# A change to a kernel

A Trainium2 kernel in raw Bass for eight cores. Each change is traced through the code before it is run; then its result is given, and at the end why.

## The inputs

From the reference program:

~~~python
kernel_name = 'mk_seq_postln_d1_jaxref_1024_d17573'
def setup_inputs(seed: int = 0):
    np.random.seed(seed)
    _w = jnp.asarray
    def _L0_attn_setup():
        import math
        import jax, jax.numpy as jnp
        import numpy as np
        DIM = 1024
        HID = 2048
        QKD = 128
        GSZ = 256
        NUM_BUCKETS = 32
        MAX_DIST = 128
        def _rel_pos_bias(rel_emb):
            pos = jnp.arange(GSZ)
            n = -(pos[None, :] - pos[:, None])
            nb = NUM_BUCKETS // 2
            ret = (n < 0).astype(jnp.int32) * nb
            n = jnp.abs(n)
            max_exact = nb // 2
            is_small = n < max_exact
            val_large = max_exact + (jnp.log(jnp.maximum(n, 1).astype(jnp.float32) / max_exact) / math.log(MAX_DIST / max_exact) * (nb - max_exact)).astype(jnp.int32)
            val_large = jnp.minimum(val_large, nb - 1)
            bucket = ret + jnp.where(is_small, n, val_large)
            return rel_emb[bucket, 0] * QKD ** 0.5
        key = jax.random.key(seed)
        ks = jax.random.split(key, 10)
        return {'x': jax.random.normal(ks[0], (4, 4096, DIM), dtype=jnp.float32), 'norm_g': jnp.ones((DIM,), jnp.float32), 'norm_b': jnp.zeros((DIM,), jnp.float32), 'W_h': 0.02 * jax.random.normal(ks[1], (DIM, HID * 2), jnp.float32), 'b_h': jnp.zeros((HID * 2,), jnp.float32), 'W_qk': 0.02 * jax.random.normal(ks[2], (DIM, QKD), jnp.float32), 'b_qk': jnp.zeros((QKD,), jnp.float32), 'qk_gamma': 1.0 + 0.02 * jax.random.normal(ks[3], (4, QKD), jnp.float32), 'qk_beta': jnp.zeros((4, QKD), jnp.float32), 'rel_emb': 0.02 * jax.random.normal(ks[4], (NUM_BUCKETS, 1), jnp.float32), 'W_o': 0.02 * jax.random.normal(ks[5], (HID, DIM), jnp.float32), 'b_o': jnp.zeros((DIM,), jnp.float32)}
    _L0_attn_in = _L0_attn_setup()
    def _L0_ffn_setup():
        import jax, jax.numpy as jnp
        import numpy as np
        HIDDEN = 1024
        INTER = 4096
        key = jax.random.key(seed)
        k1, k2, k3, k4, k5 = jax.random.split(key, 5)
        hidden_states = jax.random.normal(k1, (4, 2048, HIDDEN), dtype=jnp.float32)
        W1 = jax.random.normal(k2, (HIDDEN, INTER), dtype=jnp.float32) * (1.0 / np.sqrt(HIDDEN))
        b1 = jax.random.normal(k3, (INTER,), dtype=jnp.float32) * 0.02
        W2 = jax.random.normal(k4, (INTER, HIDDEN), dtype=jnp.float32) * (1.0 / np.sqrt(INTER))
        b2 = jax.random.normal(k5, (HIDDEN,), dtype=jnp.float32) * 0.02
        return {'hidden_states': hidden_states, 'W1': W1, 'b1': b1, 'W2': W2, 'b2': b2}
    _L0_ffn_in = _L0_ffn_setup()
    _d = {
        "L0_attn_x": _L0_attn_in["x"],
        "L0_attn_norm_g": _L0_attn_in["norm_g"],
        "L0_attn_norm_b": _L0_attn_in["norm_b"],
        "L0_attn_W_h": _L0_attn_in["W_h"],
        "L0_attn_b_h": _L0_attn_in["b_h"],
        "L0_attn_W_qk": _L0_attn_in["W_qk"],
        "L0_attn_b_qk": _L0_attn_in["b_qk"],
        "L0_attn_qk_gamma": _L0_attn_in["qk_gamma"],
        "L0_attn_qk_beta": _L0_attn_in["qk_beta"],
        "L0_attn_rel_emb": _L0_attn_in["rel_emb"],
        "L0_attn_W_o": _L0_attn_in["W_o"],
        "L0_attn_b_o": _L0_attn_in["b_o"],
        "L0_ffn_W1": _L0_ffn_in["W1"],
        "L0_ffn_b1": _L0_ffn_in["b1"],
        "L0_ffn_W2": _L0_ffn_in["W2"],
        "L0_ffn_b2": _L0_ffn_in["b2"],
    }
    _x0 = _d["L0_attn_x"]
    _d["L0_attn_x"] = jax.random.normal(jax.random.fold_in(jax.random.key(seed), 1), (8, 4096, 1024), dtype=_x0.dtype)
    del _x0
    return _d
~~~

## The kernel

This version passes the check below. Parts that the changes do not touch are left out, as marked.

~~~python
import numpy as np
import ml_dtypes
import concourse.bass as bass
import concourse.mybir as mybir
from concourse.bass_utils import run_bass_kernel_spmd
F32 = mybir.dt.float32
BF16 = mybir.dt.bfloat16
AF = mybir.ActivationFunctionType
ALU = mybir.AluOpType
DM = 1024
HID = 2048
QKD = 128
GSZ = 256
NTOK = 4096
NBUCK = 32
MAXD = 128
EPS = 1e-5
NT = 32
NB = 8
NU = 128
LAG = 8
ORDER = (6, 7, 0, 1, 2, 3, 4, 5)
def tok_tile(t):
    return 4 * ORDER[t // 4] + t % 4
P_NG, P_NB, P_BQK, P_QG, P_QB, P_BG, P_B1, P_N = 0, 8, 16, 17, 21, 25, 41, 73
def unit(u):
    if u < 32:
        return u % 8, u // 8
    return u // 4, u % 4
def v_bank(u):
    return (4, 5, 0, 1, 2, 3)[u % 6] if u < 12 else 4 + u % 2
def bias_slot(u):
    return (2, 3, 4, 5, 6, 6, 7, 7)[u] if u < 8 else u
def linkv_at(u):
    if u < 16:
        return ()
    if u < 24:
        return (2 * u - 32, 2 * u - 31)
    return (u - LAG,)
def t_slot(t):
    if t < 8:
        return (0, 0, 1, 2, 3, 4, 5, 6)[t]
    if t < 12:
        return (16, 19, 22, 25)[t - 8]
    return 16 * (t // 4) - 22 + 4 * (t % 4)
def stat_slot(t):
    return (12, 15, 18)[t - 8] if t < 11 else t_slot(t - 1)
def aff_slot(b):
    return 16 * b - 4
def qk_slot(b):
    return (10, 14)[b] if b < 2 else 16 * b
def lkt_slot(b):
    return (13, 17)[b] if b < 2 else 16 * b + 4
def pieces_before(t):
    return min(24, max(0, (t - 8) * 24 // 23))
def tiles_at(u):
    return [t for t in range(8) if t_slot(t) == u]
def block_at(slot_of, u):
    for b in range(NB):
        if slot_of(b) == u:
            return b
    return None
def build_program():
    nc = bass.Bass("TRN2", target_bir_lowering=False, dynamic_dma_scratch_size=4096)
    def din(name, shape, dtype=F32):
        return nc.dram_tensor(name, shape, dtype, kind="ExternalInput").ap()
    def dtmp(name, shape, dtype):
        return nc.dram_tensor(name, shape, dtype, kind="Internal").ap()
    x_h = din("x", [NTOK, DM])
    prm_h = din("prm", [128, P_N + 64])
    bv_h = din("bv", [128, HID])
    bo_h = din("bo", [128, DM])
    b2_h = din("b2", [128, DM])
    wv0_h = din("wv0", [4, 128, 1024])
    wv_h = din("wv", [3, 128, 4096])
    wg_h = din("wg", [4, 128, 4096])
    wqk_h = din("wqk", [128, 1024])
    wo_h = din("wo", [2, 128, 8192])
    w1_h = din("w1", [8, 128, 4096])
    w2_h = din("w2", [2, 128, 16384])
    rel_h = din("relt", [128, 512])
    out_h = nc.dram_tensor("out", [NTOK, DM], F32, kind="ExternalOutput").ap()
    v_sp = dtmp("v_sp", [NT, 128, HID], BF16)
    hd_sp = dtmp("hd_sp", [NB, 128, 1536], BF16)
    x2_sp = dtmp("x2_sp", [NTOK, DM], F32)
    x2b_sp = dtmp("x2b_sp", [NTOK, DM], BF16)
    w2_sp = dtmp("w2_sp", [2, 128, 16384], BF16)
    base = (nc.sbuf_base + 63) // 64 * 64
    def at(name, off, cols, dtype):
        return nc.alloc_sbuf_tensor_at(name, [128, cols], dtype, offset=base + off)
    nfm = at("nfm", 0, 8 * 4096, BF16)
    w1 = at("w1s", 0, 8 * 4096, BF16)
    wg = at("wgs", 65536, 4 * 4096, BF16)
    w2a = at("w2a", 65536, 16384, BF16)
    wo = at("wos", 98304, 2 * 8192, BF16)
    h1 = at("h1", 98304, 32 * 512, BF16)
    o = 131072
    biasT = at("biasT", o + 256, 512, F32)
    prm = at("prms", o + 3072, P_N + 64, F32)
    ident = prm[:, P_N:P_N + 64].bitcast(BF16)
    gs = at("gs", o + 2624, 4, F32)
    bs = at("bs", o + 2656, 4, F32)
# ... lines 103 to 140 left out
    for i in range(8):
        if i == 6:
            pb.append(nc.alloc_psum_tensor("pb6", [128, 1024], BF16))
        else:
            pb.append(nc.alloc_psum_tensor(f"pb{i}", [128, 512], F32))
    pT = pb[6]
    pT7 = pb[7][:, 0:256].bitcast(BF16)
    def sem(name):
        return nc.alloc_semaphore(name)
    def sems(name, n):
        return [nc.alloc_semaphore(f"{name}{i}") for i in range(n)]
# ... lines 152 to 156 left out
    d_bv = sems("d_bv", 4)
    d_wg = sems("d_wg", 4)
    d_wo = sems("d_wo", 2)
    d_T = sems("d_T", 2)
# ... lines 161 to 173 left out
    d_out = sems("d_out", 4)
    names = ("s_init s_initp s_zero s_wca s_wcd s_wcq s_bn s_mv s_ve s_rs s_nm s_n0 s_T s_nfa s_nfd s_aff s_vmm s_vad s_vsi s_lkv s_qk s_qks "
             "s_lk s_hd s_lkT s_lkt "
             "s_lba s_lbd s_g s_gsi s_q s_gat s_sim s_sma s_att s_wo s_xb s_pre s_x2bf s_x2f s_x2b "
             "s_w1 s_h1 s_w2 s_pr3 s_no3").split()
    S = {n: sem(n) for n in names}
    def ring(t, n):
        return t % n, t // n
    def v_buffer(w):
        if w < 16:
            return vse[:, w * 512:(w + 1) * 512]
        i = ((w // 4 - 4) % 3) * 4 + w % 4
        return vst[:, i * 512:(i + 1) * 512]
    def v_stored(q):
        i, n = ring(q - 4, 3)
        return d_vst[i], 16 * (n + 1)
    def wt(eng, s, v):
        if v > 0:
            eng.wait_ge(S[s] if isinstance(s, str) else s, v)
    def bn_half(ve, src, k, h):
        c = (k % 4) * 12 + 6 * h
        wt(ve, "s_mv", k - 3)
        ve.bn_stats(bnst[:, c:c + 6], src[:, 512 * h:512 * h + 512]).then_inc(S["s_bn"], 1)
    def bn_whole(ve, k):
        c = (k % 4) * 12
        wt(ve, "s_bn", 2 * k + 2)
        if k < 2 * NT + 8:
            wt(ve, "s_nm", k - 7)
        else:
            wt(ve, "s_no3", 2 * (k - 2 * NT - 7))
        m = (k % 8) * 2
        ve.bn_aggr(mv[:, m:m + 2], bnst[:, c:c + 12]).then_inc(S["s_mv"], 1)
    def bn_stats(ve, src, k):
        bn_half(ve, src, k, 0)
        bn_half(ve, src, k, 1)
        bn_whole(ve, k)
    def add_eps(gp, k):
        j = k % 8
        wt(gp, "s_mv", k + 1)
        gp.tensor_scalar(veps[:, j:j + 1], mv[:, 2 * j + 1:2 * j + 2], EPS, None, ALU.add).then_inc(S["s_ve"], 1)
    def power(gp, k):
        j = k % 8
        wt(gp, "s_ve", k + 1)
        gp.tensor_tensor(rstd[:, j:j + 1], veps[:, j:j + 1], mhalf[:, 0:1], ALU.pow).then_inc(S["s_rs"], 1)
    def rs_chain(gp, k):
        add_eps(gp, k)
        power(gp, k)
    def shift(gp, k):
        j = k % 8
        wt(gp, "s_rs", k + 1)
        gp.tensor_scalar(nmr[:, j:j + 1], mv[:, 2 * j:2 * j + 1], rstd[:, j:j + 1], -1.0,
                         ALU.mult, ALU.mult).then_inc(S["s_nm"], 1)
    def nfm_tok(t, c):
        b, i = divmod(t, 4)
        o_ = b * 4096 + c * 512 + i * 128
        return nfm[:, o_:o_ + 128]
    def x_tile(t):
        if t < 8:
            return xs[:, t * 1024:(t + 1) * 1024]
        i = (t - 8) % 3
        return xt[:, i * 1024:(i + 1) * 1024]
    def x_landed(eng, t):
        if t < 8:
            eng.wait_ge(d_xs[t], 16)
        else:
            i, n = ring(t - 8, 3)
            eng.wait_ge(d_x[i], 16 * (n + 1))
    def n0_tile(t):
        if t < 8:
            return n0s[:, t * 1024:(t + 1) * 1024]
        return n0[:, (t % 2) * 1024:(t % 2 + 1) * 1024]
    def emit_sync(sy):
        def load_x_first(t):
            sy.dma_start(out=x_tile(t), in_=x_h[t * 128:(t + 1) * 128, :]).then_inc(d_xs[t], 16)
        def load_bv(s):
            sy.dma_start(out=bv[:, s * 512:(s + 1) * 512],
                         in_=bv_h[:, s * 512:(s + 1) * 512]).then_inc(d_bv[s], 16)
        def load_wv_first(c):
            sy.dma_start(out=wvf[:, c * 1024:(c + 1) * 1024],
                         in_=wv0_h[c, :, :]).then_inc(d_wvf[c], 16)
        load_x_first(0)
        load_x_first(1)
        sy.dma_start(out=prm[:], in_=prm_h[:, :]).then_inc(d_prm, 16)
        load_wv_first(0)
        load_wv_first(1)
        load_x_first(2)
        load_wv_first(2)
        load_wv_first(3)
        load_x_first(3)
        load_x_first(4)
        load_bv(0)
        for t in range(5, 8):
            load_x_first(t)
        load_bv(1)
        sy.dma_start(out=wqkf[:], in_=wqk_h[:, :]).then_inc(d_wqk, 16)
        load_bv(2)
        load_bv(3)
        def load_x(t):
            i, n = ring(t - 8, 3)
            if t >= 11:
                wt(sy, "s_n0", t - 2)
            sy.dma_start(out=xt[:, i * 1024:(i + 1) * 1024], in_=x_h[t * 128:(t + 1) * 128, :]).then_inc(d_x[i], 16)
        def columns(t):
            wt(sy, "s_n0", t + 1)
            if t == 8:
                wt(sy, "s_T", 8)
            b, i = divmod(t, 4)
            dst = nfm[:, b * 4096:(b + 1) * 4096].rearrange("p (c t) -> p c t", c=8)[:, :, i * 128:(i + 1) * 128]
            sy.dma_start_transpose(out=dst, in_=n0_tile(t)).then_inc(d_T[t % 2], 16)
        def store_v(q):
            wt(sy, "s_vsi", 4 * q + 4)
            if q < 4:
                src, landed = vse[:, q * 2048:(q + 1) * 2048], d_vse
            else:
                i = (q - 4) % 3
                src, landed = vst[:, i * 2048:(i + 1) * 2048], d_vst[i]
            if q < 8:
                s, t0 = q // 2, (q % 2) * 4
                dst = bass.AP(v_sp.tensor, t0 * 128 * HID + s * 512, [[HID, 128], [128 * HID, 4], [1, 512]])
            else:
                dst = v_sp[q, :, :]
            sy.dma_start(out=dst, in_=src).then_inc(landed, 16)
        def store_h(b):
            i, n = ring(b, 2)
            wt(sy, "s_hd", b + 1)
            sy.dma_start(out=hd_sp[b, :, :], in_=hst[:, i * 1536:(i + 1) * 1536]).then_inc(d_hst[i], 16)
# ... lines 300 to 303 left out
        for u in range(0, NU + 6):
            for t in range(8, NT):
                if t_slot(t) == u:
                    columns(t)
                    if t + 3 < NT:
# ... lines 309 to 323 left out
        def load_xr(t):
            i, n = ring(t, 4)
            if n:
                wt(sy, d_x2o[i], 16 * n)
            sy.dma_start(out=xr[:, i * 1024:(i + 1) * 1024], in_=x_h[tok_tile(t) * 128:(tok_tile(t) + 1) * 128, :]).then_inc(d_xr[i], 16)
        def load_heads(b):
            i, n = ring(b, 2)
            wt(sy, d_hst[i], 16 * (ORDER[b] // 2 + 1))
            sy.dma_start(out=hring[:, i * 1536:(i + 1) * 1536], in_=hd_sp[ORDER[b], :, :]).then_inc(d_hr[i], 16)
        wt(sy, "s_vmm", NU)
        wt(sy, "s_vad", NU)
        wt(sy, "s_lkv", NU)
# ... lines 336 to 342 left out
        def store_x2(t):
            i, n = ring(t, 4)
            wt(sy, "s_x2b", t + 1)
            sy.dma_start(out=x2_sp[t * 128:(t + 1) * 128, :], in_=xr[:, i * 1024:(i + 1) * 1024]).then_inc(d_x2o[i], 16)
        def store_x2bf(t):
            i, n = ring(t, 4)
            wt(sy, "s_x2bf", t + 1)
            sy.dma_start(out=x2b_sp[t * 128:(t + 1) * 128, :],
                         in_=x2bf[:, i * 1024:(i + 1) * 1024]).then_inc(d_xbo[i], 16)
        def load_xfm(b):
            i, n = ring(b, 2)
            for k in range(4):
                wt(sy, d_xbo[k], 16 * (b + 1))
            sy.dma_start_transpose(out=xfm[:, i * 4096:(i + 1) * 4096].rearrange("p (c t) -> p c t", c=8),
                                   in_=x2b_sp[b * 512:(b + 1) * 512, :]).then_inc(d_xfm[i], 16)
        def load_w2(part, h, j):
            dst, lo, n = ((w2a, 0, 16), (w2b, 16, 8), (w2c, 24, 8))[part]
            c = lo * 512 + j * 2048
            wt(sy, d_w2p[4 * h + c // 4096], 16 * 4)
            sy.dma_start(out=dst[:, h * n * 512 + j * 2048:h * n * 512 + (j + 1) * 2048],
                         in_=w2_sp[h, :, c:c + 2048]).then_inc(d_w2[2 * part + h], 16)
        for b in range(NB):
# ... lines 365 to 368 left out
            if b + 1 < NB:
# ... lines 370 to 372 left out
                if b + 2 < NB:
                    load_heads(b + 2)
            else:
                wt(sy, "s_gat", 16 * NB)
                load_xfm(0)
# ... lines 378 to 383 left out
                    load_w2(0, 0, t % 4)
        rest = [(0, 0, 3), (2, 0, 0), (2, 0, 1), (1, 0, 0), (1, 0, 1)]
        rest += [(0, 1, 0), (0, 1, 1), (0, 1, 2), (0, 1, 3), (2, 1, 0), (2, 1, 1), (1, 1, 0), (1, 1, 1)]
        for n, (part, h, j) in enumerate(rest):
            wt(sy, "s_w1", 2 * n)
            if (part, h, j) == (1, 0, 0):
                wt(sy, "s_wo", 8 * NB)
            load_w2(part, h, j)
        for b in range(NB):
            for t in range(4 * b, 4 * b + 4):
                i = t % 4
                if b == 0:
                    wt(sy, d_x2o[i], 16 * 8)
                else:
                    wt(sy, d_out[i], 16 * b)
                sy.dma_start(out=xr[:, i * 1024:(i + 1) * 1024], in_=x2_sp[t * 128:(t + 1) * 128, :]).then_inc(d_x2r[i], 16)
            if b + 2 < NB:
                wt(sy, "s_w1", 32 * b + 32)
                load_xfm(b + 2)
            for t in range(4 * b, 4 * b + 4):
                i = t % 4
                r = tok_tile(t) * 128
                if t == NT - 1:
                    for h in range(2):
                        wt(sy, "s_no3", 2 * t + h + 1)
                        sy.dma_start(out=out_h[r:r + 128, h * 512:(h + 1) * 512],
                                     in_=xr[:, i * 1024 + h * 512:i * 1024 + (h + 1) * 512]).then_inc(d_out[i], 16)
                else:
                    wt(sy, "s_no3", 2 * t + 2)
                    sy.dma_start(out=out_h[r:r + 128, :], in_=xr[:, i * 1024:(i + 1) * 1024]).then_inc(d_out[i], 16)
        for i in range(4):
            wt(sy, d_out[i], 16 * (8 + i // 3))
    def emit_gpsimd(gp):
        gp.memset(mhalf[:], -0.5).then_inc(S["s_initp"], 1)
        def load_wv(s):
            for c in (0, 2048):
                gp.dma_start(out=wv[:, s * 4096 + c:s * 4096 + c + 2048],
                             in_=wv_h[s - 1, :, c:c + 2048]).then_inc(d_wv[s], 16)
        wt(gp, "s_initp", 1)
        def norm0(t):
            j = t % 8
            if t not in (1, 4, 5, 6, 7):
                rs_chain(gp, t)
            x_landed(gp, t)
            shift(gp, t)
            if t in (0, 3, 4, 5, 6):
                add_eps(gp, t + 1)
            wt(gp, "s_nm", t + 1)
            if t >= 10:
                wt(gp, d_T[t % 2], 16 * ((t - 8) // 2))
            gp.tensor_scalar(n0_tile(t), x_tile(t), rstd[:, j:j + 1], nmr[:, j:j + 1],
                             ALU.mult, ALU.add).then_inc(S["s_n0"], 1)
            if t in (0, 3, 4, 5, 6):
                power(gp, t + 1)
        def head_lk(b):
            wt(gp, "s_qks", b + 1)
            wt(gp, "s_init", 1)
            wt(gp, "s_lkT", b)
            gp.tensor_scalar(lkfm[:], qkf[:], gs[:, 3:4], bs[:, 3:4], ALU.mult, ALU.add).then_inc(S["s_lk"], 1)
        def heads(b):
            i, n = ring(b, 2)
            if n:
                wt(gp, d_hst[i], 16 * n)
            for k, h in ((0, 0), (1, 2)):
                gp.tensor_scalar(hst[:, i * 1536 + k * 512:i * 1536 + (k + 1) * 512], qkf[:],
                                 gs[:, h:h + 1], bs[:, h:h + 1], ALU.mult, ALU.add)
            gp.tensor_scalar(hst[:, i * 1536 + 1024:i * 1536 + 1536], qkf[:],
                             gs[:, 1:2], bs[:, 1:2], ALU.mult, ALU.add).then_inc(S["s_hd"], 1)
        def load_wo(j, p):
            c = p * 1024
            gp.dma_start(out=wo[:, j * 8192 + c:j * 8192 + c + 1024],
                         in_=wo_h[j, :, c:c + 1024]).then_inc(d_wo[j], 16)
        for t in range(NT):
            norm0(t)
            if t in (3, 6, 7):
                load_wv((1, 0, 0, 2, 3)[t - 3])
            if t == 7:
                head_lk(0)
                heads(0)
            if t == 8:
                head_lk(1)
                heads(1)
            if t % 4 == 1 and t >= 13:
                head_lk(t // 4 - 1)
                heads(t // 4 - 1)
            for k in range(pieces_before(t), pieces_before(t + 1)):
                if k == 16:
                    wt(gp, "s_wca", 4)
                    wt(gp, "s_wcd", 4)
                if k < 16:
                    j, c = k // 4, (k % 4) * 1024
                    gp.dma_start(out=wg[:, j * 4096 + c:j * 4096 + c + 1024],
                                 in_=wg_h[j, :, c:c + 1024]).then_inc(d_wg[j], 16)
                else:
                    load_wo(0, k - 16)
        head_lk(7)
        heads(7)
        def load_w1(k, j):
            o_ = ORDER[k] * 4096 + j * 1024
            gp.dma_start(out=w1[:, o_:o_ + 1024], in_=w1_h[k, :, j * 1024:(j + 1) * 1024]).then_inc(d_w1[k], 16)
        def cast_w2(p):
            h, c = p // 16, (p % 16) * 1024
            gp.dma_start(out=w2_sp[h, :, c:c + 1024], in_=w2_h[h, :, c:c + 1024]).then_inc(d_w2p[p // 4], 16)
        for b in range(NB):
            for e in range(16):
                if b and e in (0, 4, 8, 12):
                    wt(gp, "s_g", 16 * b + e)
                    load_w1(b - 1, e // 4)
                if b == 0 and e < 8:
                    if e == 0:
                        wt(gp, "s_lkv", 16)
                        wt(gp, d_vse, 16 * 4)
                    wt(gp, "s_g", e)
                    load_wo(1, e)
                if e in ((10, 14), (2, 5, 7, 10, 14), ())[min(b, 1) + b // (NB - 1)]:
                    wt(gp, "s_g", 16 * b + e)
                    cast_w2((e - 10) // 4 if b == 0 else 5 * b - 3 + (2, 5, 7, 10, 14).index(e))
            for t in range(4 * b, 4 * b + 4):
                if b == NB - 1:
                    wt(gp, "s_g", 16 * NB)
                    load_w1(7, t % 4)
                rs_chain(gp, NT + t)
                i = t % 4
                if t >= 8:
                    wt(gp, "s_x2f", t - 7)
                shift(gp, NT + t)
                if t == 0:
                    gp.wait_ge(d_b2, 16)
                wt(gp, "s_x2f", t + 1)
                gp.tensor_tensor(xr[:, i * 1024:(i + 1) * 1024], xr[:, i * 1024:(i + 1) * 1024], b2[:],
                                 ALU.add).then_inc(S["s_x2b"], 1)
        for t in range(NT):
            rs_chain(gp, 2 * NT + t)
    def emit_tensor(te):
        def warm(n):
            wt(te, "s_zero", 1)
            for _ in range(n):
                te.matmul(pb[3][:], vst[:, 0:128], vst[:, 128:640], start=True, stop=True)
        def transposes(t):
            wt(te, "s_n0", t + 1)
            if t == 0:
                te.wait_ge(d_prm, 16)
            wt(te, "s_nfa", t)
            wt(te, "s_nfd", t)
            src = n0_tile(t)
            for c in range(8):
                dst = pT[:, c * 128:(c + 1) * 128] if c < 4 else pT7[:, (c - 4) * 128:(c - 3) * 128]
                mm = te.transpose(dst, src[:, c * 128:(c + 1) * 128], ident)
            mm.then_inc(S["s_T"], 1)
        def qk(b):
            wt(te, "s_wcq", 1)
            wt(te, "s_nfa", 8)
            wt(te, "s_nfd", 8)
            wt(te, "s_aff", b - 1)
            for c in range(8):
                o_ = b * 4096 + c * 512
                mm = te.matmul(pb[7][:], wqk[:, c * 128:(c + 1) * 128], nfm[:, o_:o_ + 512],
                               start=(c == 0), stop=(c == 7))
            mm.then_inc(S["s_qk"], 1)
        def lk_transpose(b):
            wt(te, "s_lk", b + 1)
            for i in range(4):
                mm = te.transpose(pT[:, i * 128:(i + 1) * 128], lkfm[:, i * 128:(i + 1) * 128], ident)
            mm.then_inc(S["s_lkT"], 1)
        def v_unit(u):
            t, s = unit(u)
            if t == 0:
                if s:
                    te.wait_ge(d_wv[s], 16 * 2)
            if s == 0:
                wt(te, "s_nfa", min(t + 1, 8))
                wt(te, "s_nfd", min(t + 1, 8))
                wt(te, "s_aff", t // 4 - 1)
            wt(te, "s_vad", max([p + 1 for p in range(u) if v_bank(p) == v_bank(u)], default=0))
            for c in range(8):
                if u == 0:
                    wt(te, "s_wca", min(c + 1, 4))
                    wt(te, "s_wcd", c - 3)
                mm = te.matmul(pb[v_bank(u)][:], nfm_tok(t, c), wv[:, s * 4096 + c * 512:s * 4096 + (c + 1) * 512],
                               start=(c == 0), stop=(c == 7))
            mm.then_inc(S["s_vmm"], 1)
        def linkv_unit(w):
            t, s = unit(w)
            wt(te, "s_vsi", w + 1)
            wt(te, "s_lkt", t // 4 + 1)
            l_ = (t // 4 % 2) * 512 + (t % 4) * 128
            te.matmul(pb[s][:], lktm[:, l_:l_ + 128], v_buffer(w),
                      start=(t == 0), stop=(t == NT - 1)).then_inc(S["s_lkv"], 1)
        def sim(k):
            b, g = divmod(k, 2)
            if b < 2:
                wt(te, "s_hd", ORDER[b] + 1)
            else:
                wt(te, d_hr[b % 2], 16 * (b // 2))
            if k == 0:
# ... lines 579 to 581 left out
            for j in range(2):
                kk = o_ + 512 + g * 256 + j * 128
                mm = te.matmul(pb[7][:, j * 256:(j + 1) * 256], hring[:, kk:kk + 128],
                               hring[:, o_ + g * 256:o_ + (g + 1) * 256],
                               start=(j == 0), stop=(j == 1), skip_group_check=True)
            mm.then_inc(S["s_sim"], 1)
        warm(18)
        for u in range(NU):
            for t in tiles_at(u):
                for b in range(NB):
                    if lkt_slot(b) < u and (t == 0 or lkt_slot(b) >= t_slot(t - 1)):
                        wt(te, "s_lkt", b + 1)
                    if qk_slot(b) < u and (t == 0 or qk_slot(b) >= t_slot(t - 1)):
                        wt(te, "s_qks", b + 1)
                transposes(t)
                if t < 2:
                    warm((8, 6)[t])
            if (b := block_at(qk_slot, u)) is not None:
                qk(b)
            if (b := block_at(lkt_slot, u)) is not None:
                wt(te, "s_nfa", 8)
                wt(te, "s_nfd", 8)
# ... lines 604 to 611 left out
        def gate_mm(b, e):
            n = 16 * b + e
            if b == 0 and e % 4 == 0:
                te.wait_ge(d_wg[e // 4], 16 * 4)
            wt(te, "s_gsi", n - 1)
            if n < 2:
                wt(te, "s_vad", NU - 1 + n)
            for c in range(8):
                w_ = (e // 4) * 4096 + c * 512 + (e % 4) * 128
                o_ = ORDER[b] * 4096 + c * 512
                mm = te.matmul(pb[4 + n % 2][:], wg[:, w_:w_ + 128], nfm[:, o_:o_ + 512],
                               start=(c == 0), stop=(c == 7))
            mm.then_inc(S["s_g"], 1)
        def quad_mm(b, e):
            n = 16 * b + e
# ... lines 627 to 638 left out
            for g in range(2):
                for j in range(2):
                    a_ = ((b + 1) % 2) * 1024 + g * 512 + j * 256
                    v_ = (2 * g + j) * 2048 + e * 128
                    mm = te.matmul(ps[:, g * 256:(g + 1) * 256], vb[:, v_:v_ + 128], attnT[:, a_:a_ + 256],
                                   start=False, stop=(j == 1), skip_group_check=True)
            mm.then_inc(S["s_q"], 1)
        def wo_mm(t, h):
            b, i = divmod(t, 4)
            if t == 0:
                te.wait_ge(d_wo[h], 16 * 8)
            wt(te, "s_pre", 2 * t + h - 1)
            for k in range(16):
                if i == 0 and h == 0:
                    wt(te, "s_gat", 16 * b + k + 1)
                mm = te.matmul(pb[2 + h][:], gated[:, k * 512 + i * 128:k * 512 + (i + 1) * 128],
                               wo[:, h * 8192 + k * 512:h * 8192 + (k + 1) * 512], start=(k == 0), stop=(k == 15))
            mm.then_inc(S["s_wo"], 1)
        for b in range(NB):
            lag = 2 if b == 0 else 1
            for e in range(16):
                gate_mm(b, e)
# ... lines 661 to 672 left out
        for b in range(NB):
            wt(te, d_xfm[b % 2], 16 * (b // 2 + 1))
            for ci in range(32):
# ... lines 676 to 678 left out
                if n < 2:
                    wt(te, "s_gsi", 16 * NB)
                wt(te, "s_h1", n - 1)
                for c in range(8):
                    w_ = ORDER[ci // 4] * 4096 + c * 512 + (ci % 4) * 128
                    x_ = (b % 2) * 4096 + c * 512
                    mm = te.matmul(pb[4 + n % 2][:], w1[:, w_:w_ + 128], xfm[:, x_:x_ + 512],
                                   start=(c == 0), stop=(c == 7))
                mm.then_inc(S["s_w1"], 1)
            for i in range(4):
                t = 4 * b + i
                for h in range(2):
                    if t == 0:
                        wt(te, "s_gat", 16 * NB)
                        wt(te, "s_pre", 2 * NT)
                    wt(te, "s_pr3", 2 * (t - 2) + h + 1)
                    ps = pb[(i % 2) * 2 + h]
                    for ci in range(32):
                        if t == 0 and ci in (0, 16, 24):
                            part = (0, 16, 24).index(ci)
                            te.wait_ge(d_w2[2 * part + h], 16 * (4, 2, 2)[part])
                        if i == 0 and h == 0:
                            wt(te, "s_h1", 32 * b + ci + 1)
                        if ci < 16:
                            w_ = w2a[:, h * 8192 + ci * 512:h * 8192 + (ci + 1) * 512]
                        elif ci < 24:
                            w_ = w2b[:, h * 4096 + (ci - 16) * 512:h * 4096 + (ci - 15) * 512]
                        else:
                            w_ = w2c[:, h * 4096 + (ci - 24) * 512:h * 4096 + (ci - 23) * 512]
                        mm = te.matmul(ps[:], h1[:, ci * 512 + i * 128:ci * 512 + (i + 1) * 128], w_,
                                       start=(ci == 0), stop=(ci == 31))
                    mm.then_inc(S["s_w2"], 1)
    def emit_scalar(sc):
        sc.wait_ge(S["s_initp"], 1)
        sc.activation(mhalf[:, 1:2], mhalf[:, 0:1], AF.Silu)
        def cast_wv(c):
            sc.wait_ge(d_wvf[c // 2], 16)
            sc.copy(wv[:, c * 512:(c + 1) * 512], wvf[:, c * 512:(c + 1) * 512]).then_inc(S["s_wca"], 1)
        sc.wait_ge(d_prm, 16)
        def nfm_evict(t):
            wt(sc, "s_T", t + 1)
            for c in range(4):
                a = sc.activation(nfm_tok(t, c), pT[:, c * 128:(c + 1) * 128], AF.Identity,
                                  bias=prm[:, P_NB + c:P_NB + c + 1], scale=prm[:, P_NG + c:P_NG + c + 1])
            a.then_inc(S["s_nfa"], 1)
        def v_silu(w):
            if w % 4 == 0 and w >= 28:
                sc.wait_ge(*v_stored(w // 4 - 3))
                wt(sc, "s_lkv", w - 8)
            wt(sc, "s_vad", w + 1)
            sc.activation(v_buffer(w), vtmp[:, (w % 3) * 512:(w % 3 + 1) * 512], AF.Silu).then_inc(S["s_vsi"], 1)
        for u in range(NU):
            for t in tiles_at(u):
                nfm_evict(t)
                if t < 2:
                    cast_wv(2 * t)
                    cast_wv(2 * t + 1)
            if u == 8:
                sc.wait_ge(d_wqk, 16)
                sc.copy(wqk[:], wqkf[:]).then_inc(S["s_wcq"], 1)
            if (b := block_at(qk_slot, u)) is not None:
                wt(sc, "s_qk", b + 1)
                wt(sc, "s_hd", b)
                sc.activation(qkf[:], pb[7][:], AF.Silu, bias=prm[:, P_BQK:P_BQK + 1]).then_inc(S["s_qks"], 1)
            for w in range(u + 1):
                if bias_slot(w) == u:
                    v_silu(w)
        def gate_silu(b, e):
            n = 16 * b + e
            wt(sc, "s_g", n + 1)
            wt(sc, "s_gat", n - 2)
            if n == 0:
                wt(sc, "s_vsi", NU)
            sc.activation(gate[:, (n % 3) * 512:(n % 3 + 1) * 512], pb[4 + n % 2][:], AF.Silu,
                          bias=prm[:, P_BG + e:P_BG + e + 1]).then_inc(S["s_gsi"], 1)
        def x2_f32(t):
            i, k = t % 4, (NT + t) % 8
            wt(sc, "s_nm", NT + t + 1)
            wt(sc, "s_x2bf", t + 1)
            sc.activation(xr[:, i * 1024:(i + 1) * 1024], xr[:, i * 1024:(i + 1) * 1024], AF.Identity,
                          bias=nmr[:, k:k + 1], scale=rstd[:, k:k + 1]).then_inc(S["s_x2f"], 1)
        for b in range(NB):
            for e in range(16):
                gate_silu(b, e)
                if b == 0 and e == 0:
                    wt(sc, "s_lkv", NU)
                    sc.wait_ge(*v_stored(30))
                    for s in range(2):
                        sc.copy(linkv[:, s * 512:(s + 1) * 512], pb[s][:]).then_inc(S["s_lba"], 1)
                if b and e == 2:
                    x2_f32(4 * b - 1)
            for i in range(4):
                if i:
                    x2_f32(4 * b + i - 1)
        for b in range(NB):
            for ci in range(32):
                n = 32 * b + ci
                if b == 0 and ci == 4:
                    x2_f32(NT - 1)
                wt(sc, "s_w1", n + 1)
                sc.activation(h1[:, ci * 512:(ci + 1) * 512], pb[4 + n % 2][:], AF.Relu,
                              bias=prm[:, P_B1 + ci:P_B1 + ci + 1]).then_inc(S["s_h1"], 1)
    def emit_vector(ve):
        def scale_heads():
            ve.wait_ge(d_prm, 16)
            for h, scl in ((0, 1.0 / GSZ), (1, 1.0 / NTOK), (2, 1.0), (3, 1.0)):
                ve.tensor_scalar(gs[:, h:h + 1], prm[:, P_QG + h:P_QG + h + 1], scl, None, ALU.mult)
                i_ = ve.tensor_scalar(bs[:, h:h + 1], prm[:, P_QB + h:P_QB + h + 1], scl, None, ALU.mult)
            i_.then_inc(S["s_init"], 1)
        def stats_a(t):
            x_landed(ve, t)
            bn_stats(ve, x_tile(t), t)
        def nfm_evict(t):
            wt(ve, "s_T", t + 1)
            for c in range(4, 8):
                a = ve.tensor_scalar(nfm_tok(t, c), pT7[:, (c - 4) * 128:(c - 3) * 128],
                                     prm[:, P_NG + c:P_NG + c + 1], prm[:, P_NB + c:P_NB + c + 1],
                                     ALU.mult, ALU.add)
            a.then_inc(S["s_nfd"], 1)
        def affine(b, half):
            for i in range(2):
                wt(ve, d_T[i], 16 * (2 * b - 2))
            for c in range(4 * half, 4 * half + 4):
                o_ = b * 4096 + c * 512
                a = ve.tensor_scalar(nfm[:, o_:o_ + 512], nfm[:, o_:o_ + 512],
                                     prm[:, P_NG + c:P_NG + c + 1], prm[:, P_NB + c:P_NB + c + 1],
                                     ALU.mult, ALU.add)
            if half:
                a.then_inc(S["s_aff"], 1)
        def attn(k):
            b, g = divmod(k, 2)
            wt(ve, "s_sim", k + 1)
            wt(ve, "s_att", k)
            if k == 0:
                wt(ve, "s_hd", 8)
                wt(ve, "s_init", 2)
            ve.tensor_tensor(sims[:], pb[7][:], biasT[:], ALU.add).then_inc(S["s_sma"], 1)
            wt(ve, "s_sma", k + 1)
            if b >= 2:
                wt(ve, "s_q", 16 * (b - 1))
            a_ = ((b + 1) % 2) * 1024 + g * 512
            ve.scalar_tensor_tensor(attnT[:, a_:a_ + 512], sims[:], 0.0, sims[:], ALU.max, ALU.mult).then_inc(S["s_att"], 1)
        def cast_wv(c):
            ve.wait_ge(d_wvf[c // 2], 16)
            ve.tensor_copy(wv[:, c * 512:(c + 1) * 512], wvf[:, c * 512:(c + 1) * 512]).then_inc(S["s_wcd"], 1)
        def v_bias(w):
            t, s = unit(w)
            if t == 0:
                ve.wait_ge(d_bv[s], 16)
            wt(ve, "s_vmm", w + 1)
            wt(ve, "s_vsi", w - 2)
            ve.tensor_tensor(vtmp[:, (w % 3) * 512:(w % 3 + 1) * 512], pb[v_bank(w)][:],
                             bv[:, s * 512:(s + 1) * 512], ALU.add).then_inc(S["s_vad"], 1)
        ve.memset(vst[:, 0:640], 0.0).then_inc(S["s_zero"], 1)
        stats_a(0)
        stats_a(1)
        scale_heads()
        for u in range(NU):
            for t in tiles_at(u):
                nfm_evict(t)
                if t == 0:
                    stats_a(2)
                if t == 1:
                    for c in range(4, 8):
                        cast_wv(c)
            if u < 5:
                stats_a(u + 3)
            for t in range(8, NT):
                if stat_slot(t) == u:
                    stats_a(t)
            for b in range(2, NB):
                if u in (aff_slot(b), aff_slot(b) + 1):
                    affine(b, u - aff_slot(b))
            if u == 40:
                ve.wait_ge(d_rel, 16)
                ve.tensor_scalar(biasT[:], biasT[:], float(QKD) ** 0.5, None, ALU.mult).then_inc(S["s_init"], 1)
            if (b := block_at(lkt_slot, u)) is not None:
                wt(ve, "s_lkT", b + 1)
                if b >= 2:
                    wt(ve, "s_lkv", max(w for w in range(NU) if unit(w)[0] // 4 == b - 2) + 1)
                ve.tensor_copy(lktm[:, (b % 2) * 512:(b % 2 + 1) * 512], pT[:, 0:512]).then_inc(S["s_lkt"], 1)
            if u in (123, 126):
                attn((u - 123) // 3)
            for w in range(u + 1):
                if bias_slot(w) == u:
                    v_bias(w)
        def product(b, e):
            n = 16 * b + e
            wt(ve, "s_q", n + 1)
            wt(ve, "s_gsi", n + 1)
            ve.tensor_tensor(gated[:, e * 512:(e + 1) * 512], pb[n % 2][:],
                             gate[:, (n % 3) * 512:(n % 3 + 1) * 512], ALU.mult).then_inc(S["s_gat"], 1)
        def x_plus(t):
            i, n = ring(t, 4)
            if t == 0:
                ve.wait_ge(d_bo, 16)
            ve.wait_ge(d_xr[i], 16 * (n + 1))
            ve.scalar_tensor_tensor(xr[:, i * 1024:(i + 1) * 1024], xr[:, i * 1024:(i + 1) * 1024], 2.0, bo[:],
                                    ALU.mult, ALU.add).then_inc(S["s_xb"], 1)
        def pre2(t, h):
            i = t % 4
            o_ = i * 1024 + h * 512
            wt(ve, "s_wo", 2 * t + h + 1)
            wt(ve, "s_xb", t + 1)
            ve.tensor_tensor(xr[:, o_:o_ + 512], pb[2 + h][:], xr[:, o_:o_ + 512], ALU.add).then_inc(S["s_pre"], 1)
        def x2_bf16(t):
            i, k = t % 4, (NT + t) % 8
            wt(ve, "s_rs", NT + t + 1)
            if t >= 4:
                wt(ve, d_xbo[i], 16 * (t // 4))
            if t == 0:
                ve.wait_ge(*v_stored(31))
                ve.wait_ge(*v_stored(29))
            ve.tensor_scalar(x2bf[:, i * 1024:(i + 1) * 1024], xr[:, i * 1024:(i + 1) * 1024],
                             mv[:, 2 * k:2 * k + 1], rstd[:, k:k + 1], ALU.subtract, ALU.mult).then_inc(S["s_x2bf"], 1)
# ... lines 894 to 936 left out
        def _(e):
            emit_sync(e)
        @block.gpsimd
        def _(e):
            emit_gpsimd(e)
        @block.tensor
        def _(e):
            emit_tensor(e)
        @block.scalar
        def _(e):
            emit_scalar(e)
        @block.vector
        def _(e):
            emit_vector(e)
    return nc
def _bucket(n):
    nb = NBUCK // 2
    exact = nb // 2
    ret = nb if n < 0 else 0
    a = abs(n)
    if a < exact:
        return ret + a
    num = np.log(np.float32(a) / np.float32(exact), dtype=np.float32)
    den = np.float32(np.log(MAXD / exact))
    return ret + min(exact + int(np.float32(num / den) * np.float32(nb - exact)), nb - 1)
def _rel_index():
    table = np.array([_bucket(n) for n in range(-255, 256)])
    p = np.arange(128)[:, None, None]
    c = np.arange(2)[None, :, None]
    i = np.arange(256)[None, None, :]
    return table[i - (128 * c + p) + 255].reshape(128, 512)
_PROG = []
def _chunked(w, cols):
    k, n = w.shape
    r = w.reshape(k // 128, 128, n // cols, cols).transpose(2, 1, 0, 3)
    return np.ascontiguousarray(r.reshape(n // cols, 128, (k // 128) * cols))
def kernel(**inputs):
    if not _PROG:
        _PROG.append(build_program())
    nc = _PROG[0]
# ... lines 977 to 988 left out
    base = {
        "prm": np.ascontiguousarray(prm),
        "bv": np.tile(bh[:HID], (128, 1)),
        "bo": np.tile(a["L0_attn_b_o"], (128, 1)),
        "b2": np.tile(a["L0_ffn_b2"], (128, 1)),
        "wv0": _chunked(wh[:, :512], 512).reshape(128, 4, 1024).transpose(1, 0, 2).copy(),
        "wv": _chunked(wh[:, 512:HID], 512),
        "wg": _chunked(wh[:, HID:], 512),
        "wqk": _chunked(a["L0_attn_W_qk"], 128)[0],
        "wo": _chunked(a["L0_attn_W_o"], 512),
# ... lines 999 to 1007 left out
~~~

## The check

Each version is built for the chip and then run in the instruction-level simulator with its race detector on. The run must end, and the outputs must be finite and agree with the reference within bounds. A version can fail by a data race, a semaphore race, a deadlock, NaN or inf, wrong values, a read of memory that it has not written, or a refusal by the build. The simulator fills memory that was never written with NaN and refuses most reads of bytes that still belong to an earlier tile. The race detector takes semaphore waits and drains, with what follows from them, as order. Queue order serves between TensorE's matmuls and transposes, except in the row-tile case below; on another engine it does not order a compute instruction's write after an earlier compute instruction's read, whatever the distance. It also counts as data races, when nothing orders them, two engines on one PSUM bank and 32-partition quadrant, reads included; two matmuls from different row tiles of one tiling mode into one bank and quadrant; and two Pool instructions in which different Q7 cores both read or both write the same 16 partitions, the cores being counted from each operand's start partition. A wait on an engine's compute instruction covers its earlier compute instructions. Most reads of SBUF or PSUM bytes last written under another tensor's name are refused, padding included.

## Change 1, to the kernel above

~~~diff
--- before.py
+++ after.py
@@ -30,7 +30,7 @@
 def v_bank(u):
     return (4, 5, 0, 1, 2, 3)[u % 6] if u < 12 else 4 + u % 2
 def bias_slot(u):
-    return (2, 3, 4, 5, 6, 6, 7, 7)[u] if u < 8 else u
+    return (5, 5, 6, 6, 6, 7, 7, 7)[u] if u < 8 else u
 def linkv_at(u):
     if u < 16:
         return ()
@@ -44,7 +44,7 @@
         return (16, 19, 22, 25)[t - 8]
     return 16 * (t // 4) - 22 + 4 * (t % 4)
 def stat_slot(t):
-    return (12, 15, 18)[t - 8] if t < 11 else t_slot(t - 1)
+    return (9, 12, 18)[t - 8] if t < 11 else t_slot(t - 1)
 def aff_slot(b):
     return 16 * b - 4
 def qk_slot(b):
@@ -52,7 +52,7 @@
 def lkt_slot(b):
     return (13, 17)[b] if b < 2 else 16 * b + 4
 def pieces_before(t):
-    return min(24, max(0, (t - 8) * 24 // 23))
+    return min(16, max(0, (t - 8) * 16 // 23))
 def tiles_at(u):
     return [t for t in range(8) if t_slot(t) == u]
 def block_at(slot_of, u):
@@ -227,6 +227,8 @@
         b, i = divmod(t, 4)
         o_ = b * 4096 + c * 512 + i * 128
         return nfm[:, o_:o_ + 128]
+    def columns_at(c):
+        return pT[:, c * 128:(c + 1) * 128] if c < 4 else pT7[:, (c - 4) * 128:(c - 3) * 128]
     def x_tile(t):
         if t < 8:
             return xs[:, t * 1024:(t + 1) * 1024]
@@ -422,18 +424,18 @@
         wt(gp, "s_initp", 1)
         def norm0(t):
             j = t % 8
-            if t not in (1, 4, 5, 6, 7):
+            if t not in (1, 5, 6, 7):
                 rs_chain(gp, t)
             x_landed(gp, t)
             shift(gp, t)
-            if t in (0, 3, 4, 5, 6):
+            if t in (0, 4, 5, 6):
                 add_eps(gp, t + 1)
             wt(gp, "s_nm", t + 1)
             if t >= 10:
                 wt(gp, d_T[t % 2], 16 * ((t - 8) // 2))
             gp.tensor_scalar(n0_tile(t), x_tile(t), rstd[:, j:j + 1], nmr[:, j:j + 1],
                              ALU.mult, ALU.add).then_inc(S["s_n0"], 1)
-            if t in (0, 3, 4, 5, 6):
+            if t in (0, 4, 5, 6):
                 power(gp, t + 1)
         def head_lk(b):
             wt(gp, "s_qks", b + 1)
@@ -455,29 +457,26 @@
                          in_=wo_h[j, :, c:c + 1024]).then_inc(d_wo[j], 16)
         for t in range(NT):
             norm0(t)
-            if t in (3, 6, 7):
-                load_wv((1, 0, 0, 2, 3)[t - 3])
-            if t == 7:
-                head_lk(0)
-                heads(0)
-            if t == 8:
-                head_lk(1)
-                heads(1)
+            if t in (4, 6, 7):
+                load_wv((1, 0, 2, 3)[t - 4])
+            if t in (8, 9):
+                head_lk(t - 8)
+                heads(t - 8)
             if t % 4 == 1 and t >= 13:
                 head_lk(t // 4 - 1)
                 heads(t // 4 - 1)
             for k in range(pieces_before(t), pieces_before(t + 1)):
-                if k == 16:
-                    wt(gp, "s_wca", 4)
-                    wt(gp, "s_wcd", 4)
-                if k < 16:
-                    j, c = k // 4, (k % 4) * 1024
-                    gp.dma_start(out=wg[:, j * 4096 + c:j * 4096 + c + 1024],
-                                 in_=wg_h[j, :, c:c + 1024]).then_inc(d_wg[j], 16)
-                else:
-                    load_wo(0, k - 16)
-        head_lk(7)
-        heads(7)
+                j, c = k // 4, (k % 4) * 1024
+                gp.dma_start(out=wg[:, j * 4096 + c:j * 4096 + c + 1024],
+                             in_=wg_h[j, :, c:c + 1024]).then_inc(d_wg[j], 16)
+        wt(gp, "s_wca", 4)
+        wt(gp, "s_wcd", 4)
+        for p in range(8):
+            if p == 4:
+                head_lk(7)
+                heads(7)
+            wt(gp, "s_vmm", 108 + 2 * p)
+            load_wo(0, p)
         def load_w1(k, j):
             o_ = ORDER[k] * 4096 + j * 1024
             gp.dma_start(out=w1[:, o_:o_ + 1024], in_=w1_h[k, :, j * 1024:(j + 1) * 1024]).then_inc(d_w1[k], 16)
@@ -527,8 +526,7 @@
             wt(te, "s_nfd", t)
             src = n0_tile(t)
             for c in range(8):
-                dst = pT[:, c * 128:(c + 1) * 128] if c < 4 else pT7[:, (c - 4) * 128:(c - 3) * 128]
-                mm = te.transpose(dst, src[:, c * 128:(c + 1) * 128], ident)
+                mm = te.transpose(columns_at(c), src[:, c * 128:(c + 1) * 128], ident)
             mm.then_inc(S["s_T"], 1)
         def qk(b):
             wt(te, "s_wcq", 1)
@@ -717,8 +715,8 @@
         sc.wait_ge(d_prm, 16)
         def nfm_evict(t):
             wt(sc, "s_T", t + 1)
-            for c in range(4):
-                a = sc.activation(nfm_tok(t, c), pT[:, c * 128:(c + 1) * 128], AF.Identity,
+            for c in range(5):
+                a = sc.activation(nfm_tok(t, c), columns_at(c), AF.Identity,
                                   bias=prm[:, P_NB + c:P_NB + c + 1], scale=prm[:, P_NG + c:P_NG + c + 1])
             a.then_inc(S["s_nfa"], 1)
         def v_silu(w):
@@ -790,8 +788,8 @@
             bn_stats(ve, x_tile(t), t)
         def nfm_evict(t):
             wt(ve, "s_T", t + 1)
-            for c in range(4, 8):
-                a = ve.tensor_scalar(nfm_tok(t, c), pT7[:, (c - 4) * 128:(c - 3) * 128],
+            for c in range(5, 8):
+                a = ve.tensor_scalar(nfm_tok(t, c), columns_at(c),
                                      prm[:, P_NG + c:P_NG + c + 1], prm[:, P_NB + c:P_NB + c + 1],
                                      ALU.mult, ALU.add)
             a.then_inc(S["s_nfd"], 1)
@@ -841,8 +839,10 @@
                 if t == 1:
                     for c in range(4, 8):
                         cast_wv(c)
-            if u < 5:
-                stats_a(u + 3)
+            if u < 4:
+                stats_a(u + 3 + (u > 1))
+            if u == 1:
+                stats_a(5)
             for t in range(8, NT):
                 if stat_slot(t) == u:
                     stats_a(t)
~~~

### Trace

1. Hunks in order.
- `bias_slot`: u<8 becomes (5,5,6,6,6,7,7,7); moves `v_bias` (DVE) and `v_silu` (ACT); `vtmp` ring of 3, `s_vmm`, `s_vad`, `s_vsi`, banks from `v_bank`.
- `stat_slot`: tiles 8, 9 move from slots 12, 15 to 9, 12; `d_x`, `s_mv`, `s_nm`.
- `pieces_before`: 16 pieces, only `wg`.
- `columns_at`: new helper; c<4 is `pT` (bank 6), c>=4 is `pT7` (bank 7).
- `norm0`: tile 4's `add_eps`/`power` no longer issued inside tile 3; `s_ve`, `s_rs`.
- Pool loop: `load_wv(1)` after t=4; `head_lk`/`heads` 0, 1 at t=8, 9; `load_wo(0, p)` after the loop behind `s_vmm`; `head_lk(7)` at p=4.
- `transposes`: destination through `columns_at`.
- ACT `nfm_evict`: c=0..4.
- DVE `nfm_evict`: c=5..7.
- DVE stats: u=0:3; u=1:4 and 5; u=2:6; u=3:7.

2. `transposes(t)` destinations. `pT = pb[6]` and `pT7 = pb[7][:, 0:256].bitcast(BF16)`. `columns_at(c)` returns the same expression as the removed line, so chunks 0..3 land in bank 6, bytes 0..1023, and chunks 4..7 in bank 7, 256 bytes each: c=4 at bytes 0..255, c=5 at 256..511, c=6 at 512..767, c=7 at 768..1023, all 128 partitions. `mm.then_inc(S["s_T"], 1)` sits on c=7. The writes are unchanged.

3. The two evictions. ACT: `wt(sc, "s_T", t + 1)`, then `for c in range(5)`: c=0..3 read bank 6, c=4 reads `pT7[:, 0:128]`, bank 7. The operand is a bf16 PSUM read on ScalarE at an aligned address, written by transpose c=4 under the name `pb7`, output in SBUF; bias column `P_NB + 4` = 12 and scale column 4 lie inside `prm`. It is legal, and chunks 0..4 plus 5..7 cover all eight. DVE: `wt(ve, "s_T", t + 1)`, then c=5, 6, 7 read `pT7[:, 128:512]`, bank 7 as well. In the passing version ACT read only bank 6 here and DVE only bank 7.

4. Does anything order ACT's read of c=4 against DVE's reads of c=5..7 for the same t? Trip t=0 (u=0, `tiles_at(0)` = [0, 1]). ACT's waits before it: `s_initp` 1, `d_prm` 16, `s_T` 1. DVE's waits before it: `d_xs[0]`, `d_xs[1]`, `s_bn` 2 and 4, `d_prm` 16, `s_T` 1. `s_T` 1 follows from `s_n0` 1, `s_zero` and `d_prm` 16, which rest on Pool's chain, DVE's `bn_aggr` and `memset` and the loads, none on ACT. `s_nfa` is incremented after c=4 and is waited on only by TensorE in the printed code (`wt(te, "s_nfa", t)` and its like); `s_nfd` likewise. DVE's eviction 0 precedes every later transpose, so `s_nfa` 1 cannot reach it through TensorE, and ACT's eviction 0 cannot learn of `s_nfd` 1. Both engines read bank 7, all four quadrants, with no order either way. The Trainium skill, PSUM — Partial Sum Buffer, states that two engines on one bank and quadrant collide, read against read and at disjoint columns included; the check counts this as a data race. Trip t=4 (u=3): both wait `s_T` 5; the earlier trip is ordered through `s_nfa` 4 and `s_nfd` 4, the same trip is not. Trip t=7 (u=6): `s_T` 8, the same gap. The race is present at every t from 0 to 7.

5. Is t=0 reached? Pool `norm0(0)`: `rs_chain(0)` needs `s_mv` 1 from `stats_a(0)`; `add_eps(1)` needs `s_mv` 2 from `stats_a(1)`, both issued before DVE's loop. `s_n0` reaches 1, and TensorE after `warm(18)` runs `transposes(0)`. No changed line stands in the way.

6. `norm0` counts. `s_ve` and `s_rs` increments come in order 0, 1 (inside t=0), 2, 3, 4 (each by `rs_chain`), 5, 6, 7 (inside t=4, 5, 6), 8 onward. `power(k)` waits `s_ve` k+1 and `shift(k)` waits `s_rs` k+1; each count is met by its own index. `add_eps(5)` inside `norm0(4)` waits `s_mv` 6, given by `stats_a(5)` at u=1, ahead of DVE's `nfm_evict(4)` at u=3. `add_eps(6)` needs `stats_a(6)` at u=2, `add_eps(7)` needs `stats_a(7)` at u=3. DVE order is 0..7 ascending, so `s_mv` counts hold and no cycle forms.

7. `bias_slot` and banks. u=0..5 use banks 4, 5, 0, 1, 2, 3; `v_unit(6)` reuses bank 4 and waits `s_vad` 1, `v_unit(7)` waits `s_vad` 2. DVE issues `v_bias(0)`, `v_bias(1)` at slot 5, after `nfm_evict(6)`. TensorE at u=6 runs `transposes(7)` first, then waits. DVE slot 6: `nfm_evict(7)`, then w=2, 3, 4; `v_bias(3)` waits `s_vsi` 1 from ACT's slot 5, `v_bias(4)` waits 2. Slot 7: `v_bias(5)` waits `s_vsi` 3 (ACT slot 6), `v_bias(7)` waits 5 and `s_vmm` 8. All are reachable, and `wt(ve, "s_vsi", w - 2)` still guards the `vtmp` ring.

8. `stat_slot`. `stats_a(8)` at slot 9 waits `d_x[0]` 16, `s_mv` 5, `s_nm` 1; `stats_a(9)` at 12 waits `d_x[1]`. The lines that issue `load_x` for 8..10 are left out; `load_x` itself has no wait for t<11.

9. Heads. `head_lk(0)` now follows `norm0(8)`, which needs `s_mv` 9 at DVE slot 9; it waits `s_qks` 1 (ACT slot 10). `lk_transpose(0)` at slot 13 needs `s_lk` 1: available. `norm0(9)` needs DVE slot 12, which needs only `s_vmm` up to 12. ACT slot 14 waits `s_hd` 1 from `heads(0)`; `head_lk(1)` waits `s_qks` 2 and `s_lkT` 1, in time for slot 17. `columns(8)` needs `s_n0` 9, now earlier in Pool's order. No cycle here.

10. Weights. `load_wv`: t=4 gives 1, t=6 gives 2, t=7 gives 3; `v_unit(8)` waits `d_wv[1]` 32. `pieces_before(8)` = 0, `(20)` = 8, `(31)` = 16, `(32)` = 16: sixteen pieces, four per `d_wg[j]`, matching `16 * 4`. The removed waits `s_wca` 4 and `s_wcd` 4 return before `load_wo(0, 0)`. Eight pieces give `d_wo[0]` 128, matching `16 * 8`.

11. `head_lk(7)` at p=4. Pool waits `s_vmm` 108, 110, 112, 114, then `head_lk(7)` waits `s_qks` 8 (slot 112) and gives `s_lk` 8 for `lkt_slot(7)` = 116. `s_vmm` 114 needs only units 0..113, so TensorE does not block first. p=7 waits 122. Besides `h1`, what aliases `wo` lies in allocation lines left out, and parts of `quad_mm`, `sim` and `kernel` are left out too; these loads only move later.

12. Weighing. Steps 5 to 11 show no deadlock or miscount in the printed lines. Step 4 shows ACT and DVE reading bank 7 with no semaphore between them, on every schedule, at the first eviction, before any other changed place except Pool's first `norm0`. The version is expected to fail by that PSUM bank conflict, reported as a data race.

Verdict before the run: it fails with a data race (chance of passing: 3 in 100).

### Result

The version failed with a data race.

~~~text
PsumBankConflict: PSUM bank conflict (core 0): Activation READ(pb7) and the earlier DVE READ(pb7) both use PSUM bank 7, partitions 0-31, and nothing orders them: the earlier instruction is DVE instruction #18 and engine Activation is only synchronized with DVE instructions through #7.
Prior Instruction I-12988 : DVE TensorScalarPtr out=[dt.bfloat16@nfm_43_set+3584:[[32768, 128], [1, 128]]] in=[dt.bfloat16@pb7_set+384:[[1024, 128], [1, 128]], dt.float32@prms_50_set+7:[[137, 128], [1, 1]], dt.float32@prms_50_set+15:[[137, 128], [1, 1]]] op0=AluOpType.mult reverse0=False op1=AluOpType.add reverse1=False apply_transpose=False is_tensor_scalar_addr=False is_scalar_tensor_tensor=False is_tensor_tensor_scan=False negate_second_output=False  update:S[s_nfd]++1
Current Instruction I-11587 : ACT Activation out=[dt.bfloat16@nfm_43_set+2048:[[32768, 128], [1, 128]]] in=[dt.bfloat16@pb7_set:[[1024, 128], [1, 128]], dt.float32@prms_50_set+12:[[137, 128], [1, 1]], dt.float32@prms_50_set+4:[[137, 128], [1, 1]], 0] func=ActivationFunctionType.Identity  update:S[s_nfa]++1
~~~

## Trying a fix

Step 4 found this: Activation reads pb7 at offset 0 (c=4, bias column 12), DVE reads pb7+384 (c=7), unordered in bank 7. ACT needs its fifth chunk in bank 6; `pb6` has 1024 bf16 columns, so `columns_at` can split at 5, keeping the changed eviction split.

~~~diff
--- before.py
+++ after.py
@@ -229,5 +229,5 @@
         return nfm[:, o_:o_ + 128]
     def columns_at(c):
-        return pT[:, c * 128:(c + 1) * 128] if c < 4 else pT7[:, (c - 4) * 128:(c - 3) * 128]
+        return pT[:, c * 128:(c + 1) * 128] if c < 5 else pT7[:, (c - 4) * 128:(c - 3) * 128]
     def x_tile(t):
         if t < 8:
~~~

Chunks 0..4 fill columns 0..639 of bank 6, read only by ACT in the evictions; chunks 5..7 stay in bank 7, read only by DVE. Transposes and both evictions share the helper, and TensorE still waits `s_nfa` and `s_nfd` before reuse. The main risk is a second fault: `norm0(8)` no longer follows `head_lk(0)`, and the layout of `n0` and `xt` is left out. That risk is moderate. Chance of passing: 82 in 100.

The patched version passed the check.

The run confirms that splitting `columns_at` at 5 cures the fault in the simulator; the patched version was not run on a chip. No wait is added, and the change's split of five chunks against three stands. The risk that the forecast named, the unprinted layout of `n0` and `xt`, rests on left-out lines and brought no fault. The other hunks were not tested alone.

## Why change 1 failed

The rule comes from the message and from the Trainium skill, PSUM — Partial Sum Buffer, which agree: two engines may not use one bank and quadrant with nothing to keep their accesses apart in time, read against read and at disjoint columns included. In the kernel before the change the wait for `s_T` sufficed, because ACT's evictions read bank 6 alone and DVE's read bank 7 alone. A run on a chip would be harmed where the two reads overlap in time, since that page reports an error status and mostly wrong read data for such reads.

The trace in hindsight. The verdict was right, by the real cause. Steps 3 and 4 decided it and hold. Step 12's aside that only Pool's first `norm0` precedes the first eviction among the changed places omits `transposes(0)`, whose rewritten line also runs before it. Steps 8 and 11 rested on left-out lines (the first `load_x` calls, what aliases `wo`), and step 4's claim on who waits for `s_nfa` covered printed code only; the message confirms that ACT lacked the order. The patched version alters only `columns_at`, so the schedule changes of steps 6 to 11 hold together in the simulator. The trace named no second fault, and the run showed none.

To carry over. When PSUM evictions are rebalanced between ScalarE and VectorE, list the bank of every chunk each engine now reads. If both touch one bank and quadrant behind only the producer's semaphore, even as reads of disjoint columns, they conflict.
